# Staggering the score blocks of neighbouring heads across half-steps, with a new job timetable, a fourth position buffer and a single transposed-input buffer

A Trainium2 kernel in raw Bass, reviewed for correctness before it was run.

## The reference

~~~python
import numpy as np
import jax
import jax.numpy as jnp
def _softmax(x, axis=-1):
    return jax.nn.softmax(x, axis=axis)
def _gelu(x):
    return jax.nn.gelu(x, approximate=True)
def _silu(x):
    return jax.nn.silu(x)
def _sigmoid(x):
    return jax.nn.sigmoid(x)
def _layernorm(x, axis=-1, eps=1e-05):
    m = jnp.mean(x, axis=axis, keepdims=True)
    v = jnp.var(x, axis=axis, keepdims=True)
    return (x - m) / jnp.sqrt(v + eps)
def _scatter_add(tgt, idx, src, axis=0):
    return tgt.at[idx].add(src)
def _segment_sum(src, seg, n):
    return jax.ops.segment_sum(src, seg, n)
kernel_name = 'mk_prb_d1_jaxref_r8_bee50d'
def setup_inputs(seed: int=0):
    np.random.seed(seed)
    _w = jnp.asarray
    def _L0_attn_setup():
        import jax, jax.numpy as jnp
        import numpy as np
        import math
        D = 128
        H = 16
        DH = D // H
        def sinusoidal_pe(length, d):
            pos = jnp.arange(length, dtype=jnp.float32)[:, None]
            div = jnp.exp(jnp.arange(0, d, 2, dtype=jnp.float32) * (-math.log(10000.0) / d))
            ang = pos * div
            return jnp.stack([jnp.sin(ang), jnp.cos(ang)], axis=-1).reshape(length, d)
        def _relative_shift(pos_score):
            B, Hh, S1, S2 = pos_score.shape
            padded = jnp.concatenate([jnp.zeros((B, Hh, S1, 1), pos_score.dtype), pos_score], axis=-1)
            padded = padded.reshape(B, Hh, S2 + 1, S1)
            return padded[:, :, 1:].reshape(B, Hh, S1, S2)
        key = jax.random.key(seed)
        ks = jax.random.split(key, 12)
        s = 0.02
        x = jax.random.normal(ks[0], (2, 256, D), dtype=jnp.float32)
        return {'x': x, 'ln_g': jnp.ones((D,), jnp.float32), 'ln_b': jnp.zeros((D,), jnp.float32), 'Wq': jax.random.normal(ks[1], (D, D), jnp.float32) * s, 'bq': jnp.zeros((D,), jnp.float32), 'Wk': jax.random.normal(ks[2], (D, D), jnp.float32) * s, 'bk': jnp.zeros((D,), jnp.float32), 'Wv': jax.random.normal(ks[3], (D, D), jnp.float32) * s, 'bv': jnp.zeros((D,), jnp.float32), 'Wp': jax.random.normal(ks[4], (D, D), jnp.float32) * s, 'Wo': jax.random.normal(ks[5], (D, D), jnp.float32) * s, 'bo': jnp.zeros((D,), jnp.float32), 'u_bias': jax.random.normal(ks[6], (H, DH), jnp.float32) * 0.05, 'v_bias': jax.random.normal(ks[7], (H, DH), jnp.float32) * 0.05}
    _L0_attn_in = _L0_attn_setup()
    def _L0_ffn_setup():
        import jax, jax.numpy as jnp
        import numpy as np
        import math
        D_IN = 128
        FEATURES = (512, 512, 128)
        BATCH, SEQ = (8, 256)
        def _conn_dense(kernel_bool, x):
            w = jnp.where(kernel_bool, jnp.float32(1.0), jnp.float32(-1.0))
            return x @ w
        key = jax.random.key(seed)
        kx, kk0, kk1, kk2 = jax.random.split(key, 4)
        x = jax.random.normal(kx, (BATCH, SEQ, D_IN), dtype=jnp.float32)
        k0 = jax.random.randint(kk0, (2 * D_IN, FEATURES[0]), 0, 2).astype(jnp.bool_)
        k1 = jax.random.randint(kk1, (FEATURES[0], FEATURES[1]), 0, 2).astype(jnp.bool_)
        k2 = jax.random.randint(kk2, (FEATURES[1], FEATURES[2]), 0, 2).astype(jnp.bool_)
        s0 = jnp.asarray(1.0 / math.sqrt(2 * D_IN), dtype=jnp.float32)
        s1 = jnp.asarray(1.0 / math.sqrt(FEATURES[0]), dtype=jnp.float32)
        s2 = jnp.asarray(1.0 / math.sqrt(FEATURES[1]), dtype=jnp.float32)
        return {'x': x, 'k0': k0, 'k1': k1, 'k2': k2, 's0': s0, 's1': s1, 's2': s2}
    _L0_ffn_in = _L0_ffn_setup()
    _d = {'L0_attn_x': _L0_attn_in['x'], 'L0_attn_ln_g': _L0_attn_in['ln_g'], 'L0_attn_ln_b': _L0_attn_in['ln_b'], 'L0_attn_Wq': _L0_attn_in['Wq'], 'L0_attn_bq': _L0_attn_in['bq'], 'L0_attn_Wk': _L0_attn_in['Wk'], 'L0_attn_bk': _L0_attn_in['bk'], 'L0_attn_Wv': _L0_attn_in['Wv'], 'L0_attn_bv': _L0_attn_in['bv'], 'L0_attn_Wp': _L0_attn_in['Wp'], 'L0_attn_Wo': _L0_attn_in['Wo'], 'L0_attn_bo': _L0_attn_in['bo'], 'L0_attn_u_bias': _L0_attn_in['u_bias'], 'L0_attn_v_bias': _L0_attn_in['v_bias'], 'L0_ffn_k0': _L0_ffn_in['k0'], 'L0_ffn_k1': _L0_ffn_in['k1'], 'L0_ffn_k2': _L0_ffn_in['k2'], 'L0_ffn_s0': _L0_ffn_in['s0'], 'L0_ffn_s1': _L0_ffn_in['s1'], 'L0_ffn_s2': _L0_ffn_in['s2']}
    _x0 = _d['L0_attn_x']
    _d['L0_attn_x'] = jax.random.normal(jax.random.fold_in(jax.random.key(seed), 1), (16, 512, 128), dtype=_x0.dtype)
    del _x0
    return _d
def reference(L0_attn_x, L0_attn_ln_g, L0_attn_ln_b, L0_attn_Wq, L0_attn_bq, L0_attn_Wk, L0_attn_bk, L0_attn_Wv, L0_attn_bv, L0_attn_Wp, L0_attn_Wo, L0_attn_bo, L0_attn_u_bias, L0_attn_v_bias, L0_ffn_k0, L0_ffn_k1, L0_ffn_k2, L0_ffn_s0, L0_ffn_s1, L0_ffn_s2):
    def _L0_attn_ref(x, ln_g, ln_b, Wq, bq, Wk, bk, Wv, bv, Wp, Wo, bo, u_bias, v_bias):
        import jax, jax.numpy as jnp
        import numpy as np
        import math
        D = 128
        H = 16
        DH = D // H
        def sinusoidal_pe(length, d):
            pos = jnp.arange(length, dtype=jnp.float32)[:, None]
            div = jnp.exp(jnp.arange(0, d, 2, dtype=jnp.float32) * (-math.log(10000.0) / d))
            ang = pos * div
            return jnp.stack([jnp.sin(ang), jnp.cos(ang)], axis=-1).reshape(length, d)
        def _relative_shift(pos_score):
            B, Hh, S1, S2 = pos_score.shape
            padded = jnp.concatenate([jnp.zeros((B, Hh, S1, 1), pos_score.dtype), pos_score], axis=-1)
            padded = padded.reshape(B, Hh, S2 + 1, S1)
            return padded[:, :, 1:].reshape(B, Hh, S1, S2)
        B, S, Dm = x.shape
        dh = Dm // H
        scale = dh ** (-0.5)
        pe = sinusoidal_pe(S, Dm)
        mu = jnp.mean(x, axis=-1, keepdims=True)
        var = jnp.var(x, axis=-1, keepdims=True)
        xn = (x - mu) / jnp.sqrt(var + 1e-05) * ln_g + ln_b
        q = (xn @ Wq + bq).reshape(B, S, H, dh)
        k = (xn @ Wk + bk).reshape(B, S, H, dh)
        v = (xn @ Wv + bv).reshape(B, S, H, dh)
        p = (pe @ Wp).reshape(S, H, dh)
        content = jnp.einsum('bihd,bjhd->bhij', q + u_bias, k)
        pos = jnp.einsum('bihd,jhd->bhij', q + v_bias, p)
        pos = _relative_shift(pos)
        attn = jax.nn.softmax((content + pos) * scale, axis=-1)
        head = jnp.einsum('bhij,bjhd->bihd', attn, v).reshape(B, S, Dm)
        return head @ Wo + bo
    def _L0_ffn_ref(x, k0, k1, k2, s0, s1, s2):
        import jax, jax.numpy as jnp
        import numpy as np
        import math
        D_IN = 128
        FEATURES = (512, 512, 128)
        BATCH, SEQ = (8, 256)
        def _conn_dense(kernel_bool, x):
            w = jnp.where(kernel_bool, jnp.float32(1.0), jnp.float32(-1.0))
            return x @ w
        h = jnp.concatenate([x, -x], axis=-1)
        h = s0 * _conn_dense(k0, h)
        h = jax.nn.relu(h) * 2
        h = s1 * _conn_dense(k1, h)
        h = jax.nn.relu(h) * 2
        h = s2 * _conn_dense(k2, h)
        return h
    x = L0_attn_x
    xn = _layernorm(x, axis=-1)
    x = x + _L0_attn_ref(xn, L0_attn_ln_g, L0_attn_ln_b, L0_attn_Wq, L0_attn_bq, L0_attn_Wk, L0_attn_bk, L0_attn_Wv, L0_attn_bv, L0_attn_Wp, L0_attn_Wo, L0_attn_bo, L0_attn_u_bias, L0_attn_v_bias) + _L0_ffn_ref(xn, L0_ffn_k0, L0_ffn_k1, L0_ffn_k2, L0_ffn_s0, L0_ffn_s1, L0_ffn_s2)
    return x
_drawn_inputs = setup_inputs
def setup_inputs(seed=0):
    import zlib
    import numpy as np
    out = dict(_drawn_inputs(seed))
    spreads = {'L0_attn_ln_g': (1.0, 0.6),
     'L0_attn_ln_b': (0.0, 0.8),
     'L0_attn_bq': (0.0, 0.8),
     'L0_attn_bk': (0.0, 2.0),
     'L0_attn_bv': (0.0, 0.8),
     'L0_attn_bo': (0.0, 0.333)}
    factors = {'L0_attn_Wq': 8.0,
     'L0_attn_Wk': 8.0,
     'L0_attn_Wv': 8.0,
     'L0_attn_Wp': 8.0,
     'L0_attn_Wo': 5.584,
     'L0_attn_u_bias': 8.0,
     'L0_attn_v_bias': 8.0}
    for name, (base, spread) in spreads.items():
        noise = np.random.default_rng([zlib.crc32(name.encode()), seed]).standard_normal(out[name].shape)
        drawn = base * np.exp(spread * noise) if base else spread * noise
        out[name] = jnp.asarray(drawn.astype(out[name].dtype))
    for name, factor in factors.items():
        out[name] = (out[name] * factor).astype(out[name].dtype)
    return out
~~~

## The kernel before

This version passed the check below.

~~~python
from contextlib import ExitStack
import concourse.bass as bass
from concourse import mybir
ALU = mybir.AluOpType
ACT = mybir.ActivationFunctionType
F32 = mybir.dt.float32
F32R = mybir.dt.float32r
U8 = mybir.dt.uint8
P = 128
EPS = 1e-5
GROUP = 4
ROWS = 26
def attention_mlp(nc, x, consts, stack_w, wp, pe_t, k0, k1, k2, out):
    B, S, D = x.shape
    H, DH = 16, 8
    assert D == P and H * DH == P and S == 512 and k0.shape[1] == S
    NT = S // P
    UNITS = B * H
    GROUPS = H // GROUP
    F1, F2 = k0.shape[1], k1.shape[1]
    C1, C2 = F1 // P, F2 // P
    SCALE = float(DH) ** -0.5
    PITCH = S + 1
    SHIFT_LAG = 3
    CONTENT_LAG = 6
    TURN_H = 2 * CONTENT_LAG + 3
    VALUES_H = TURN_H + 1
    HEADS_SLOT = CONTENT_LAG + 2
    N_X = 4
    N_POS = 3
    N_SC = 6
    N_SHIFT = 6
    N_PT = 4
    N_ACT = 3
    shift = nc.dram_tensor("shift", [N_SHIFT, S * PITCH], F32, kind="Internal").ap()
    heads_d = nc.dram_tensor("heads_d", [(DH + 1) * H, NT, P], F32, kind="Internal").ap()
    with ExitStack() as ctx:
        def sb(name, shape, dt=F32):
            return ctx.enter_context(nc.sbuf_tensor(name, shape, dt))
        def psum(name, shape):
            return ctx.enter_context(nc.psum_tensor(name, shape, F32))
        def sem(name):
            return ctx.enter_context(nc.semaphore(name))
        c_sb = sb("c_sb", [P, consts.shape[1]])
        at = [0]
        def const(width):
            at[0] += width
            return c_sb[:, at[0] - width:at[0]]
        id_sb = const(P)
        cols = const(8)
        G, BB, BO, S0, S1, S2, LOW_Q, LOW_K = (cols[:, i:i + 1] for i in range(8))
        bv_row = const(D)
        w_sb = {n: const(D) for n in ("v", "o")}
        bias_q = const(GROUPS)
        bk_rows = const(GROUPS * DH).rearrange("p (g d) -> p g d", d=DH)
        uk_rows = const(GROUPS * DH).rearrange("p (g d) -> p g d", d=DH)
        u_all = const(D).rearrange("p (h d) -> p h d", d=DH)
        v_all = const(D).rearrange("p (h d) -> p h d", d=DH)
        assert at[0] == consts.shape[1]
        stack_w_sb = sb("stack_w_sb", [P, 2, GROUPS * P])
        wq, wk = stack_w_sb[:, 0, :], stack_w_sb[:, 1, :]
        bias_k = sb("bias_k", [P, GROUPS])
        biased = sb("biased", [P, H, DH])
        by_bias = sb("by_bias", [P, 2, H])
        bk_uk = sb("bk_uk", [P, GROUPS, DH])
        col2 = sb("col2", [P, 2])
        w0 = sb("w0", [P, F1], F32R)
        w1 = sb("w1", [P, C1, F2], F32R)
        w2 = sb("w2", [P, C2, D], F32R)
        half_pow = sb("half_pow", [P, NT])
        x_sb = sb("x_sb", [P, N_X, NT, D])
        x1_sb = sb("x1_sb", [P, NT, D])
        z_sb = sb("z_sb", [P, NT, D])
        stats = sb("stats", [P, 2, NT, 6])
        mv = sb("mv", [P, 2, NT, 2])
        var_eps = sb("var_eps", [P, 2, NT])
        rstd = sb("rstd", [P, 2, NT])
        x1_t = sb("x1_t", [P, 2, 2, S], F32R)
        z_t = sb("z_t", [P, S])
        QS = sb("q_stack", [P, GROUPS, S], F32R)
        KS = sb("k_stack", [P, GROUPS, S], F32R)
        PS = sb("p_stack", [P, GROUPS, S], F32R)
        v_sb = sb("v_sb", [P, 2, NT, H, DH + 1])
        pos_sb = sb("pos_sb", [P, N_POS, NT, PITCH])
        sc_sb = sb("sc_sb", [P, N_SC, NT, S])
        nmax = sb("nmax", [P, N_SC, NT])
        pt_sb = sb("pt_sb", [P, N_PT, S])
        o_sb = sb("o_sb", [P, H, P])
        o_t = sb("o_t", [P, S])
        sums_t = sb("sums_t", [P, S])
        wp_sb, pe_sb = o_t, sums_t
        stage = pt_sb[:, :, :].rearrange("p a c -> p (a c)").bitcast(U8)
        k0_u8 = stage[:, 0:2 * F1].rearrange("p (a n) -> p a n", a=2)
        k1_u8 = stage[:, 2 * F1:2 * F1 + C1 * F2].rearrange("p (a n) -> p a n", a=C1)
        k2_u8 = stage[:, 2 * F1 + C1 * F2:2 * F1 + C1 * F2 + C2 * D].rearrange("p (a n) -> p a n", a=C2)
        act_sb = sb("act_sb", [P, N_ACT, S])
        h1 = sb("h1", [P, C1, 2, S], F32R)
        h2 = sb("h2", [P, C2, 2, S], F32R)
        y_t = sb("y_t", [P, S])
        ps_pos = psum("ps_pos", [P, 2, S])
        ps_con = psum("ps_con", [P, 2, S])
        ps_pt = psum("ps_pt", [P, 2, S])
        ps_av = psum("ps_av", [P, 4, P])
        ps_job = psum("ps_job", [P, S])
        s_w = sem("s_w")
        s_wb = sem("s_wb")
        s_ones = sem("s_ones")
        s_bias = sem("s_bias")
        s_wf = sem("s_wf")
        s_x = [sem(f"s_x{i}") for i in range(N_X)]
        s_chain = sem("s_chain")
        s_pool = sem("s_pool")
        s_st1, s_st2 = sem("s_st1"), sem("s_st2")
        s_rstd = sem("s_rstd")
        s_x1, s_z = sem("s_x1n"), sem("s_z")
        s_job = sem("s_job")
        s_jev = sem("s_jev")
        s_hl = sem("s_hl")
        s_qs, s_ks, s_ps = sem("s_qs"), sem("s_ks"), sem("s_ps")
        s_pos, s_con = sem("s_pos"), sem("s_con")
        s_pe = sem("s_pe")
        s_out_w = [sem(f"s_pout{i}") for i in range(N_POS)]
        s_in = [sem(f"s_in{i}") for i in range(N_SC)]
        s_ttr = sem("s_ttr")
        s_sub = sem("s_sub")
        s_pt = sem("s_pt")
        s_exp = sem("s_exp")
        s_av = sem("s_av")
        s_oev = sem("s_oev")
        s_hw, s_hr = sem("s_hw"), sem("s_hr")
        s_inv = sem("s_inv")
        s_norm = sem("s_norm")
        s_out = sem("s_out")
        ONES = 5
        def wait(eng, s, n):
            if n > 0:
                eng.wait_ge(s, n)
        ORDER = []
        AT = {}
        def add(half, name, b, c=0, many=1):
            AT.setdefault(half, []).append((name, b, c, 0, many))
            for i in range(1, many):
                AT.setdefault(half + i, []).append((name, b, c, i, many))
        START = ((0, "TZ", 0), (1, "QG", 0), (2, "PG", 0), (3, "KG", 0))
        FIRST = ((0, "T1", 0), (0, "V", 0), (1, "QG", 1), (2, "PG", 1), (3, "KG", 1), (4, "QG", 2), (5, "PG", 2),
                 (6, "L0", 0), (7, "KG", 2), (8, "L0", 1), (9, "L0", 2), (10, "L0", 3), (11, "PG", 3),
                 (12, "QG", 3), (13, "L1", 0), (14, "L1", 1), (15, "KG", 3), (18, "L1", 2), (19, "L1", 3),
                 (29, "L2", 0, 2))
        FIRST_NEXT = ((16, "T1", 0), (17, "TZ", 0), (20, "QG", 0), (21, "L0", 0), (22, "V", 0), (23, "KG", 0),
                      (24, "L0", 1), (25, "L0", 2), (26, "L0", 3), (28, "QG", 1))
        LAST = ((27, "WO", 0), (28, "TY", 0))
        THIS = ((0, "L1", 0, 2), (3, "KG", 1), (4, "QG", 2), (5, "L1", 1, 2), (7, "KG", 2), (8, "L1", 2, 2),
                (12, "QG", 3), (13, "L1", 3, 2), (15, "KG", 3), (30, "L2", 0, 2))
        NEXT = ((2, "T1", 0), (17, "TZ", 0), (18, "L0", 0), (20, "QG", 0), (21, "L0", 1), (22, "V", 0),
                (23, "KG", 0), (24, "L0", 2), (25, "L0", 3), (29, "QG", 1))
        for half, name, c in START:
            add(half - 32, name, 0, c)
        for it in range(B + 1):
            for b, todo in ((it - 1, LAST), (it, THIS if it else FIRST), (it + 1, NEXT if it else FIRST_NEXT)):
                for half, name, c, *many in todo if 0 <= b < B else ():
                    add(32 * it + half, name, b, c, *many)
        HALVES = range(-32, 2 * UNITS + 32)
        STEPS = range(-16, UNITS + 16)
        for h in HALVES:
            ORDER += [j[:3] for j in AT.get(h, []) if j[3] == j[4] - 1]
        JOB = {j: i + 1 for i, j in enumerate(ORDER)}
        def parts(h):
            return AT.get(h, [])
        def taken(h):
            return [j[:3] for j in AT.get(h, []) if j[3] == j[4] - 1]
        def job(name, b, c=0):
            return JOB[(name, b, c)] if b >= 0 else 0
        SPLITS = ("T1", "L0", "L1", "QG", "KG", "PG")
        ACTS = {}
        for j in ORDER:
            if j[0] in SPLITS:
                ACTS[j] = len(ACTS)
        STATS_SLOTS, NORM_SLOTS = (6, 8), (7, 10)
        NORMAL_HALF = 2 * (HEADS_SLOT + 2) + 2
        def unit(n, lag):
            return n - lag if 0 <= n - lag < UNITS else None
        def half_of(h, lag):
            k = h - lag
            return divmod(k, 2) if 0 <= k < 2 * UNITS else (None, None)
        def scale_rows(eng, b, k):
            src, dst = ((x_sb[:, b % N_X], x1_sb), (x1_sb, z_sb))[k]
            for t in range(NT):
                last = eng.tensor_scalar(dst[:, t, :], src[:, t, :], mv[:, k, t, 0:1], rstd[:, k, t:t + 1],
                                         ALU.subtract, ALU.mult)
            last.then_inc((s_x1, s_z)[k], 1)
        block = ctx.enter_context(nc.Block())
        @block.sync
        def _(sp):
            def load_x(b):
                wait(sp, s_out, 16 * (b - N_X + 1))
                sp.dma_start(x_sb[:, b % N_X], x[b].rearrange("(p t) d -> p t d", t=NT)) \
                  .then_inc(s_x[b % N_X], 16)
            load_x(0)
            for dst, src in ((c_sb[:, :], consts), (stack_w_sb[:, :, :].rearrange("p a c -> p (a c)"), stack_w),
                             (wp_sb[:, :], wp), (pe_sb[:, :], pe_t)):
                sp.dma_start(dst, src).then_inc(s_w, 16)
            for dst, src in ((k0_u8, k0), (k1_u8, k1), (k2_u8, k2)):
                sp.dma_start(dst, src.rearrange("(a p) n -> p a n", p=P)).then_inc(s_wb, 16)
            load_x(1)
            for n in STEPS:
                it, slot = n // 16, n % 16
                if it >= 2 and slot == 1:
                    sp.wait_ge(s_jev, job("TY", it - 2))
                    sp.dma_start(out[it - 2].rearrange("(p t) d -> p t d", t=NT),
                                 x_sb[:, (it - 2) % N_X]).then_inc(s_out, 16)
                if 0 <= it and it + 2 < B and slot == 4:
                    load_x(it + 2)
                if it >= 1 and slot == HEADS_SLOT:
                    sp.wait_ge(s_oev, 4 * it)
                    for t in range(NT):
                        sp.dma_start(heads_d[:, t, :].rearrange("(d h) c -> d h c", h=H),
                                     o_sb[32 * t:32 * t + DH + 1, :, :]).then_inc(s_hw, 16)
                if it >= 1 and slot == HEADS_SLOT + 2:
                    sp.wait_ge(s_hw, 16 * NT * it)
                    wait(sp, s_job, job("WO", it - 2))
                    if it == 1:
                        sp.wait_ge(s_job, job("PG", 0, GROUPS - 1))
                    wait(sp, s_norm, it - 1)
                    sp.dma_start(o_t[:, :], heads_d[0:P].rearrange("p t c -> p (t c)")).then_inc(s_hr, 16)
                    for d in range(DH):
                        sp.dma_start(sums_t[H * d:H * d + H, :],
                                     heads_d[P:P + H].rearrange("p t c -> p (t c)")).then_inc(s_hr, 16)
                u = unit(n, 0)
                if u is not None:
                    sp.wait_ge(s_pe, 2 * (u + 1))
                    if u >= N_SHIFT:
                        v = u - N_SHIFT
                        sp.wait_ge(s_in[v % N_SC], 16 * (v // N_SC + 1))
                    sp.dma_start(shift[u % N_SHIFT].rearrange("(p c) -> p c", p=P),
                                 pos_sb[:, u % N_POS].rearrange("p t c -> p (t c)")) \
                      .then_inc(s_out_w[u % N_POS], 16)
            sp.wait_ge(s_jev, job("TY", B - 1))
            sp.dma_start(out[B - 1].rearrange("(p t) d -> p t d", t=NT), x_sb[:, (B - 1) % N_X]).then_inc(s_out, 16)
            sp.wait_ge(s_out, 16 * B)
        @block.gpsimd
        def _(pool):
            done = [0]
            def own(ins):
                done[0] += 1
                ins.then_inc(s_pool, 1)
                pool.wait_ge(s_pool, done[0])
            pool.memset(half_pow[:, :], -0.5).then_inc(s_ones, 1)
            pool.memset(pos_sb[:, :, :, 0:1], 0.0).then_inc(s_ones, 1)
            pool.memset(v_sb[:, :, :, :, DH:DH + 1], 1.0).then_inc(s_ones, 1)
            def norm(b, k):
                pool.wait_ge((s_st1, s_st2)[k], b + 1)
                own(pool.tensor_scalar(var_eps[:, k, :], mv[:, k, :, 1], EPS, None, ALU.add))
                own(pool.tensor_tensor(rstd[:, k, :], var_eps[:, k, :], half_pow[:, :], ALU.pow))
                if b == 0:
                    pool.sem_inc(s_rstd, 1)
                else:
                    wait(pool, s_job, job(("T1", "TZ")[k], b - 1))
                    scale_rows(pool, b, k)
            def split(name, b, c):
                k = ACTS[(name, b, c)]
                src = act_sb[:, k % N_ACT, :]
                pool.wait_ge(s_jev, job(name, b, c))
                if name in ("QG", "KG", "PG"):
                    dst, low, ready = {"QG": (QS, LOW_Q, s_qs), "KG": (KS, LOW_K, s_ks),
                                       "PG": (PS, LOW_K, s_ps)}[name]
                    dst = dst[:, c, :]
                    if b > 0:
                        pool.wait_ge(s_con, NT * (H * (b - 1) + GROUP * (c + 1)))
                    own(pool.tensor_tensor(dst, src, low.broadcast_to([P, S]), ALU.mult))
                    pool.tensor_tensor(dst, src, dst.bitcast(F32), ALU.subtract).then_inc(s_hl, 1)
                    pool.wait_ge(s_hl, k + 1)
                    pool.sem_inc(ready, 1)
                else:
                    dst, read = {"T1": (x1_t[:, b % 2], job("L0", b - 2, C1 - 1)),
                                 "L0": (h1[:, c], job("L1", b - 1, C2 - 1)),
                                 "L1": (h2[:, c], job("L2", b - 1))}[name]
                    wait(pool, s_job, read)
                    own(pool.tensor_copy(dst[:, 0, :], src))
                    pool.tensor_tensor(dst[:, 1, :], src, dst[:, 0, :].bitcast(F32), ALU.subtract) \
                        .then_inc(s_hl, 1)
            norm(0, 0)
            norm(0, 1)
            pool.wait_ge(s_ones, ONES)
            for h in HALVES:
                n = h // 2
                it, slot = n // 16, n % 16
                for name, b, c in taken(h):
                    if name in SPLITS:
                        split(name, b, c)
                if it + 2 < B and h % 2 == 0 and slot in NORM_SLOTS:
                    norm(it + 2, NORM_SLOTS.index(slot))
        @block.scalar
        def _(act):
            act.wait_ge(s_w, 64)
            act.wait_ge(s_ones, ONES)
            act.wait_ge(s_bias, 3)
            def take_job(name, b, c):
                k = job(name, b, c)
                if name in ("V", "WO", "TY"):
                    return
                act.wait_ge(s_job, k)
                if name in SPLITS:
                    wait(act, s_hl, ACTS[(name, b, c)] - N_ACT + 1)
                    dst = act_sb[:, ACTS[(name, b, c)] % N_ACT, :]
                if name in ("T1", "PG"):
                    last = act.copy(dst, ps_job[:, :])
                elif name == "TZ":
                    last = act.activation(z_t[:, :].rearrange("d (p t) -> d t p", t=NT),
                                          ps_job[:, :].rearrange("d (t p) -> d t p", t=NT),
                                          ACT.Identity, bias=BB, scale=G)
                elif name in ("QG", "KG"):
                    bias = (bias_q, bias_k)[name == "KG"]
                    last = act.activation(dst, ps_job[:, :], ACT.Identity, bias=bias[:, c:c + 1], scale=1.0)
                elif name in ("L0", "L1"):
                    k = ("L0", "L1").index(name)
                    last = act.activation(dst, ps_job[:, :], ACT.Relu, scale=col2[:, k:k + 1])
                else:
                    wait(act, s_job, job("TY", b - 1))
                    last = act.activation(y_t[:, :], ps_job[:, :], ACT.Identity, bias=BO, scale=S2)
                last.then_inc(s_jev, 1)
            for h in HALVES:
                u, i = half_of(h, 2 * SHIFT_LAG)
                if i == 0:
                    act.wait_ge(s_out_w[u % N_POS], 16 * (u // N_POS + 1))
                    wait(act, s_pt, 2 * (u - N_SC + 1))
                    act.dma_start(sc_sb[:, u % N_SC].rearrange("p t c -> p (t c)"),
                                  shift[u % N_SHIFT, S:S + S * S].rearrange("(p c) -> p c", p=P)) \
                       .then_inc(s_in[u % N_SC], 16)
                u, i = half_of(h, 0)
                if u is not None:
                    act.wait_ge(s_pos, h + 1)
                    if i == 0 and u >= N_POS:
                        act.wait_ge(s_out_w[u % N_POS], 16 * (u // N_POS))
                    act.copy(pos_sb[:, u % N_POS, 2 * i:2 * i + 2, 1:PITCH], ps_pos[:, :, :]).then_inc(s_pe, 1)
                u, i = half_of(h, TURN_H)
                if u is not None:
                    k = 2 * u + i
                    act.wait_ge(s_pt, k + 1)
                    if k == 0:
                        act.wait_ge(s_wf, 1)
                    wait(act, s_av, k - 1)
                    act.activation(pt_sb[:, 2 * i:2 * i + 2, :], ps_pt[:, :, :], ACT.Exp, scale=-1.0) \
                       .then_inc(s_exp, 1)
                for j in taken(h):
                    take_job(*j)
        @block.vector
        def _(dve):
            done = [0]
            def own(ins):
                done[0] += 1
                ins.then_inc(s_chain, 1)
                dve.wait_ge(s_chain, done[0])
            dve.memset(ps_av[:, :, :], 0.0).then_inc(s_ones, 1)
            def norm_stats(b, k):
                src = (x_sb[:, b % N_X], x1_sb[:, :, :])[k]
                if k == 0:
                    dve.wait_ge(s_x[b % N_X], 16 * (b // N_X + 1))
                    wait(dve, s_x1, b)
                else:
                    dve.wait_ge(s_x1, b + 1)
                    wait(dve, s_z, b)
                for t in range(NT):
                    last = dve.bn_stats(stats[:, k, t, :], src[:, t, :])
                own(last)
                for t in range(NT):
                    last = dve.bn_aggr(mv[:, k, t, :], stats[:, k, t, :])
                last.then_inc((s_st1, s_st2)[k], 1)
            def take_job(name, b, c):
                if name not in ("V", "WO", "TY"):
                    return
                dve.wait_ge(s_job, job(name, b, c))
                if name == "V":
                    wait(dve, s_av, 2 * H * (b - 1))
                    last = dve.tensor_tensor(
                        v_sb[:, b % 2, :, :, 0:DH],
                        ps_job[:, :].rearrange("p (j h d) -> p j h d", j=NT, d=DH),
                        bv_row.rearrange("p (h d) -> p h d", d=DH).unsqueeze(1)
                        .broadcast_to([P, NT, H, DH]), ALU.add)
                elif name == "WO":
                    last = dve.tensor_tensor(y_t[:, :], ps_job[:, :], y_t[:, :], ALU.add)
                else:
                    x_out = x_sb[:, b % N_X].rearrange("p t c -> p (t c)")
                    last = dve.tensor_tensor(x_out, ps_job[:, :], x_out, ALU.add)
                last.then_inc(s_jev, 1)
            for k in range(2):
                norm_stats(0, k)
                dve.wait_ge(s_rstd, k + 1)
                scale_rows(dve, 0, k)
            dve.wait_ge(s_w, 64)
            def heads_first(w):
                return w.rearrange("p (h r) -> p h r", r=32)
            for i, (w, by) in enumerate(((wk, u_all), (wp_sb[:, :], v_all))):
                own(dve.tensor_tensor(biased[:, :, :], heads_first(w)[:, :, 0:DH], by, ALU.mult))
                own(dve.reduce_sum(by_bias[:, i, :], biased[:, :, :], axis=mybir.AxisListType.X))
                for r in (ROWS - 2, ROWS - 1):
                    last = dve.tensor_copy(heads_first(w)[:, :, r], by_bias[:, i, :])
                last.then_inc(s_bias, 1)
            own(dve.tensor_tensor(bk_uk[:, :, :], bk_rows, uk_rows, ALU.mult))
            dve.reduce_sum(bias_k[:, :], bk_uk[:, :, :], axis=mybir.AxisListType.X).then_inc(s_bias, 1)
            dve.tensor_scalar(col2[:, 0:2], cols[:, 3:5], 2.0, None, ALU.mult).then_inc(s_ones, 1)
            dve.wait_ge(s_wb, 48)
            half0 = y_t[:, :]
            dve.tensor_scalar(w0[:, :], k0_u8[:, 0, :], 2.0, None, ALU.mult)
            own(dve.tensor_scalar(half0, k0_u8[:, 1, :], 2.0, None, ALU.mult))
            dve.tensor_tensor(w0[:, :], w0[:, :].bitcast(F32), half0, ALU.subtract)
            dve.tensor_scalar(w1[:, :, :], k1_u8, 2.0, -1.0, ALU.mult, ALU.add)
            own(dve.tensor_scalar(w2[:, :, :], k2_u8, 2.0, -1.0, ALU.mult, ALU.add))
            dve.sem_inc(s_wf, 1)
            for h in HALVES:
                n = h // 2
                it, slot = n // 16, n % 16
                m, i = half_of(h, 2 * CONTENT_LAG)
                if m is not None:
                    if i == 0:
                        dve.wait_ge(s_in[m % N_SC], 16 * (m // N_SC + 1))
                    for t in (2 * i, 2 * i + 1):
                        dve.wait_ge(s_con, NT * m + t + 1)
                        dve.tensor_tensor_reduce(sc_sb[:, m % N_SC, t, :], ps_con[:, t % 2, :],
                                                 sc_sb[:, m % N_SC, t, :], -SCALE, 3.4e38, ALU.add, ALU.min,
                                                 nmax[:, m % N_SC, t:t + 1]).then_inc(s_ttr, 1)
                    for t in (2 * i, 2 * i + 1):
                        dve.wait_ge(s_ttr, NT * m + t + 1)
                        dve.tensor_scalar(sc_sb[:, m % N_SC, t, :], sc_sb[:, m % N_SC, t, :],
                                          nmax[:, m % N_SC, t:t + 1], None, ALU.subtract).then_inc(s_sub, 1)
                o, i = half_of(h, VALUES_H)
                if i == 1 and o % 4 == 3:
                    dve.wait_ge(s_av, 2 * (o + 1))
                    wait(dve, s_hw, 16 * NT * (o // H))
                    dve.tensor_copy(o_sb[:, o % H - 3:o % H + 1, :], ps_av[:, :, :]).then_inc(s_oev, 1)
                for j in taken(h):
                    take_job(*j)
                part = h % 32 - NORMAL_HALF
                if it >= 1 and 0 <= part < NT:
                    if part == 0:
                        dve.wait_ge(s_hr, 16 * (DH + 1) * it)
                    cut = slice(part * P, (part + 1) * P)
                    dve.reciprocal(sums_t[:, cut], sums_t[:, cut]).then_inc(s_inv, 1)
                if it >= 1 and part == NT:
                    dve.wait_ge(s_inv, NT * it)
                    dve.tensor_tensor(o_t[:, :], o_t[:, :], sums_t[:, :], ALU.mult).then_inc(s_norm, 1)
                if it + 2 < B and h % 2 == 0 and slot in STATS_SLOTS:
                    norm_stats(it + 2, STATS_SLOTS.index(slot))
        @block.tensor
        def _(pe):
            pe.wait_ge(s_w, 64)
            pe.wait_ge(s_ones, ONES)
            pe.wait_ge(s_bias, 3)
            def job_parts(name, b, c):
                if name == "QG":
                    return [lambda: pe.matmul(ps_job[:, :], wq[:, c * P:(c + 1) * P],
                                              z_t[:, :].rearrange("d (p t) -> d t p", t=NT), start=True, stop=True)]
                if name == "KG":
                    return [lambda: pe.matmul(ps_job[:, :], wk[:, c * P:(c + 1) * P], z_t[:, :],
                                              start=True, stop=True)]
                if name == "PG":
                    return [lambda: pe.matmul(ps_job[:, :], wp_sb[:, c * P:(c + 1) * P], pe_sb[:, :],
                                              start=True, stop=True)]
                if name == "WO":
                    def output():
                        pe.wait_ge(s_norm, b + 1)
                        return pe.matmul(ps_job[:, :], w_sb["o"], o_t[:, :], start=True, stop=True)
                    return [output]
                if name in ("T1", "TZ", "V", "TY"):
                    def block(t):
                        dst, cut = ps_job[:, t * P:(t + 1) * P], slice(t * P, (t + 1) * P)
                        if name == "V":
                            return pe.matmul(dst, z_t[:, cut], w_sb["v"], start=True, stop=True)
                        if name == "TY":
                            return pe.transpose(dst, y_t[:, cut], id_sb)
                        src, ready = ((x1_sb, s_x1), (z_sb, s_z))[name == "TZ"]
                        if t == 0:
                            pe.wait_ge(ready, b + 1)
                        return pe.transpose(dst, src[:, t, :], id_sb)
                    return [lambda t=t: block(t) for t in range(NT)]
                w, src, before = {"L0": (w0, x1_t[:, b % 2].unsqueeze(1), [("T1", b, 0)]),
                                  "L1": (w1, h1, [("L0", b, a) for a in range(C1)]),
                                  "L2": (w2, h2, [("L1", b, a) for a in range(C2)])}[name]
                def product(a, hl):
                    if name == "L0" and b == 0 and c == 0:
                        pe.wait_ge(s_wf, 1)
                    if hl == 0:
                        pe.wait_ge(s_hl, ACTS[before[a]] + 1)
                    lhs = w[:, c * P:(c + 1) * P] if name == "L0" else w[:, a, c * P:(c + 1) * P]
                    return pe.matmul(ps_job[:, :], lhs, src[:, a, hl, :],
                                     start=(a == 0 and hl == 0), stop=(a == len(before) - 1 and hl == 1))
                return [lambda a=a, hl=hl: product(a, hl) for a in range(len(before)) for hl in range(2)]
            def do_job(name, b, c, part, many):
                k, todo = job(name, b, c), job_parts(name, b, c)
                first, end = (-(-len(todo) * i // many) for i in (part, part + 1))
                if part == 0:
                    wait(pe, s_jev, k - 1)
                for i in range(first, end):
                    last = todo[i]()
                if end == len(todo):
                    last.then_inc(s_job, 1)
            def at(u):
                h = u % H
                base = 32 * (h % GROUP)
                return slice(base, base + ROWS), h // GROUP
            def positions(u, t):
                b, (rows, g) = u // H, at(u)
                if t == 0 and u % GROUP == 0:
                    pe.wait_ge(s_qs, GROUPS * b + g + 1)
                    pe.wait_ge(s_ps, g + 1 if b == 0 else GROUPS)
                if t % 2 == 0:
                    wait(pe, s_pe, 2 * u + t // 2)
                ins = pe.matmul(ps_pos[:, t % 2, :], QS[rows, g, t * P:(t + 1) * P], PS[rows, g, :],
                                start=True, stop=True)
                if t % 2 == 1:
                    ins.then_inc(s_pos, 1)
            def content(u, t):
                b, (rows, g) = u // H, at(u)
                if t == 0 and u % GROUP == 0:
                    pe.wait_ge(s_ks, GROUPS * b + g + 1)
                wait(pe, s_ttr, NT * u + t - 1)
                pe.matmul(ps_con[:, t % 2, :], QS[rows, g, t * P:(t + 1) * P], KS[rows, g, :],
                          start=True, stop=True).then_inc(s_con, 1)
            def turn(u, i):
                if i == 0:
                    pe.wait_ge(s_sub, NT * (u + 1))
                wait(pe, s_exp, 2 * u + i)
                for j in (2 * i, 2 * i + 1):
                    for t in range(NT):
                        last = pe.transpose(ps_pt[:, j % 2, t * P:(t + 1) * P],
                                            sc_sb[:, u % N_SC, t, j * P:(j + 1) * P], id_sb)
                last.then_inc(s_pt, 1)
            def values(u, i):
                b, h = u // H, u % H
                if i == 0:
                    if h == 0:
                        pe.wait_ge(s_jev, job("V", b))
                    if h % 4 == 0:
                        wait(pe, s_oev, u // 4)
                pe.wait_ge(s_exp, 2 * u + i + 1)
                for j in (2 * i, 2 * i + 1):
                    for t in range(NT):
                        last = pe.matmul(ps_av[32 * t:32 * t + DH + 1, h % 4, :], v_sb[:, b % 2, j, h, :],
                                         pt_sb[:, j, t * P:(t + 1) * P], start=(j == 0), stop=(j == NT - 1))
                last.then_inc(s_av, 1)
            for half in HALVES:
                u, i = half_of(half, 0)
                m, k = half_of(half, 2 * CONTENT_LAG)
                for t in range(2):
                    if u is not None:
                        positions(u, 2 * i + t)
                    if m is not None:
                        content(m, 2 * k + t)
                u, i = half_of(half, TURN_H)
                if u is not None:
                    turn(u, i)
                u, i = half_of(half, VALUES_H)
                if u is not None:
                    values(u, i)
                for j in parts(half):
                    do_job(*j)
def kernel(**inputs):
    import numpy as np
    import concourse.bacc as bacc
    from concourse.bass_utils import run_bass_kernel_spmd
    D, S, H, DH = 128, 512, 16, 8
    GR = H // GROUP
    def rows_by_dim(a):
        return np.ascontiguousarray(np.asarray(a).reshape(H, DH, D).transpose(1, 0, 2).reshape(D, D))
    def spread(a):
        a = np.asarray(a)
        lead = a.shape[:-1]
        o = np.zeros((*lead, H, 32), a.dtype)
        for piece in range(3):
            o[..., DH * piece:DH * piece + DH] = a.reshape(*lead, H, DH)
        return o.reshape(*lead, H * 32)
    pos = np.arange(S, dtype=np.float32)[:, None]
    div = np.exp(np.arange(0, D, 2, dtype=np.float32) * np.float32(-np.log(10000.0) / D)).astype(np.float32)
    ang = (pos * div).astype(np.float32)
    pe = np.stack([np.sin(ang), np.cos(ang)], axis=-1).reshape(S, D).astype(np.float32)
    g = {k[3:]: np.asarray(v) for k, v in inputs.items()}
    def every(a):
        return np.broadcast_to(np.asarray(a).reshape(1, -1), (D, np.asarray(a).size))
    row = np.arange(D) % 32
    low_q = ((row >= 2 * DH) & (row < 3 * DH)).astype(np.float32).reshape(D, 1)
    low_k = (((row >= DH) & (row < 2 * DH)) | (row == ROWS - 1)).astype(np.float32).reshape(D, 1)
    ones_rows = np.zeros((H, 32), np.float32)
    ones_rows[:, 3 * DH:ROWS] = 1.0
    bias_q = np.where(ones_rows.reshape(-1) > 0, np.float32(1.0), spread(g["attn_bq"].reshape(1, D))[0])
    bk, u = g["attn_bk"].reshape(H, DH), g["attn_u_bias"].reshape(H, DH)
    bk_rows = np.zeros((H, 32, DH), np.float32)
    uk_rows = np.zeros((H, 32, DH), np.float32)
    for r in range(3 * DH):
        bk_rows[:, r, 0] = bk[:, r % DH]
        uk_rows[:, r, 0] = 1.0
    for r in range(3 * DH, ROWS):
        bk_rows[:, r] = bk
        uk_rows[:, r] = u
    def by_row(a):
        return np.ascontiguousarray(np.moveaxis(a.reshape(GR, D, -1), 0, 1)).reshape(D, -1)
    vectors = [g["attn_ln_g"], g["attn_ln_b"], g["attn_bo"], every(g["ffn_s0"])[:, 0], every(g["ffn_s1"])[:, 0],
               every(g["ffn_s2"])[:, 0]]
    consts = np.concatenate(
        [np.eye(D, dtype=np.float32)] + [v.reshape(D, 1) for v in vectors] + [low_q, low_k]
        + [every(g["attn_bv"]), g["attn_Wv"], rows_by_dim(g["attn_Wo"]), by_row(bias_q), by_row(bk_rows),
           by_row(uk_rows), every(g["attn_u_bias"]), every(g["attn_v_bias"])], axis=1)
    data = {
        "x": g["attn_x"], "consts": consts,
        "stack_w": np.concatenate([spread(g["attn_Wq"]), spread(g["attn_Wk"])], axis=1),
        "wp": spread(g["attn_Wp"]), "pe_t": np.ascontiguousarray(pe.T),
        "k0": g["ffn_k0"], "k1": g["ffn_k1"], "k2": g["ffn_k2"],
    }
    nc = bacc.Bacc("TRN2", target_bir_lowering=False, num_devices=1)
    arrays, args = {}, []
    for name, a in data.items():
        a = np.ascontiguousarray(a)
        arrays[f"in_{name}"] = a
        args.append(nc.dram_tensor(f"in_{name}", a.shape, mybir.dt.from_np(a.dtype), kind="ExternalInput").ap())
    out = nc.dram_tensor("out", g["attn_x"].shape, F32, kind="ExternalOutput").ap()
    attention_mlp(nc, *args, out)
    r = run_bass_kernel_spmd(nc, [arrays], core_ids=[0])
    return r.results[0]["out"]
~~~

## The change

Each half-step now takes one 128-row score block from each of two neighbouring heads, instead of two blocks of one head, so that the position and content matmuls of a half fall on four different 32-row groups of the PE array. A head's four blocks therefore spread over four halves, and the semaphore targets come from closed-form counts (`score_halves`, `scored`, `content_end`). The later stages move back by two halves and the projection and MLP jobs get a new timetable. A fourth position slot covers the longer lifetime, paid for by keeping only one copy of `x1_t`.

~~~diff
--- before.py
+++ after.py
@@ -20,15 +20,15 @@
     F1, F2 = k0.shape[1], k1.shape[1]
     C1, C2 = F1 // P, F2 // P
     SCALE = float(DH) ** -0.5
     PITCH = S + 1
-    SHIFT_LAG = 3
+    SHIFT_H = 8
     CONTENT_LAG = 6
-    TURN_H = 2 * CONTENT_LAG + 3
+    TURN_H = 2 * CONTENT_LAG + 5
     VALUES_H = TURN_H + 1
-    HEADS_SLOT = CONTENT_LAG + 2
+    HEADS_SLOT = CONTENT_LAG + 3
     N_X = 4
-    N_POS = 3
+    N_POS = 4
     N_SC = 6
     N_SHIFT = 6
     N_PT = 4
     N_ACT = 3
@@ -74,9 +74,9 @@
         stats = sb("stats", [P, 2, NT, 6])
         mv = sb("mv", [P, 2, NT, 2])
         var_eps = sb("var_eps", [P, 2, NT])
         rstd = sb("rstd", [P, 2, NT])
-        x1_t = sb("x1_t", [P, 2, 2, S], F32R)
+        x1_t = sb("x1_t", [P, 2, S], F32R)
         z_t = sb("z_t", [P, S])
         QS = sb("q_stack", [P, GROUPS, S], F32R)
         KS = sb("k_stack", [P, GROUPS, S], F32R)
         PS = sb("p_stack", [P, GROUPS, S], F32R)
@@ -144,16 +144,16 @@
         START = ((0, "TZ", 0), (1, "QG", 0), (2, "PG", 0), (3, "KG", 0))
         FIRST = ((0, "T1", 0), (0, "V", 0), (1, "QG", 1), (2, "PG", 1), (3, "KG", 1), (4, "QG", 2), (5, "PG", 2),
                  (6, "L0", 0), (7, "KG", 2), (8, "L0", 1), (9, "L0", 2), (10, "L0", 3), (11, "PG", 3),
                  (12, "QG", 3), (13, "L1", 0), (14, "L1", 1), (15, "KG", 3), (18, "L1", 2), (19, "L1", 3),
-                 (29, "L2", 0, 2))
-        FIRST_NEXT = ((16, "T1", 0), (17, "TZ", 0), (20, "QG", 0), (21, "L0", 0), (22, "V", 0), (23, "KG", 0),
-                      (24, "L0", 1), (25, "L0", 2), (26, "L0", 3), (28, "QG", 1))
-        LAST = ((27, "WO", 0), (28, "TY", 0))
-        THIS = ((0, "L1", 0, 2), (3, "KG", 1), (4, "QG", 2), (5, "L1", 1, 2), (7, "KG", 2), (8, "L1", 2, 2),
-                (12, "QG", 3), (13, "L1", 3, 2), (15, "KG", 3), (30, "L2", 0, 2))
-        NEXT = ((2, "T1", 0), (17, "TZ", 0), (18, "L0", 0), (20, "QG", 0), (21, "L0", 1), (22, "V", 0),
-                (23, "KG", 0), (24, "L0", 2), (25, "L0", 3), (29, "QG", 1))
+                 (31, "L2", 0, 2))
+        FIRST_NEXT = ((16, "T1", 0), (17, "TZ", 0), (20, "L0", 0), (21, "L0", 1), (22, "L0", 2), (23, "QG", 0),
+                      (24, "V", 0), (25, "KG", 0), (26, "L0", 3))
+        LAST = ((29, "WO", 0), (30, "TY", 0))
+        THIS = ((1, "QG", 1), (2, "L1", 0, 2), (4, "KG", 1), (5, "L1", 1, 2), (8, "QG", 2), (9, "L1", 2, 2),
+                (12, "L1", 3, 2), (14, "KG", 2), (15, "QG", 3), (16, "KG", 3), (31, "L2", 0, 2))
+        NEXT = ((11, "T1", 0), (17, "TZ", 0), (18, "L0", 0), (19, "L0", 1), (20, "L0", 2), (21, "L0", 3),
+                (23, "QG", 0), (24, "V", 0), (25, "KG", 0))
         for half, name, c in START:
             add(half - 32, name, 0, c)
         for it in range(B + 1):
             for b, todo in ((it - 1, LAST), (it, THIS if it else FIRST), (it + 1, NEXT if it else FIRST_NEXT)):
@@ -181,8 +181,19 @@
             return n - lag if 0 <= n - lag < UNITS else None
         def half_of(h, lag):
             k = h - lag
             return divmod(k, 2) if 0 <= k < 2 * UNITS else (None, None)
+        def blocks(h, lag):
+            u, i = divmod(h - lag, 2)
+            return [(v, t) for v, t in ((u - 1, i + 2), (u, i)) if 0 <= v < UNITS]
+        def content_end(u):
+            return 2 * u + 3 + 2 * CONTENT_LAG
+        def score_halves(h):
+            return min(max(h + 1, 0), 2 * UNITS + 2)
+        def scored(h, lag):
+            k = h - lag
+            return 0 if k < 0 else min(k + 1, 2) + 2 * max(min(k, 2 * UNITS - 1) - 1, 0) \
+                + min(max(k - 2 * UNITS + 1, 0), 2)
         def scale_rows(eng, b, k):
             src, dst = ((x_sb[:, b % N_X], x1_sb), (x1_sb, z_sb))[k]
             for t in range(NT):
                 last = eng.tensor_scalar(dst[:, t, :], src[:, t, :], mv[:, k, t, 0:1], rstd[:, k, t:t + 1],
@@ -224,11 +235,11 @@
                     sp.dma_start(o_t[:, :], heads_d[0:P].rearrange("p t c -> p (t c)")).then_inc(s_hr, 16)
                     for d in range(DH):
                         sp.dma_start(sums_t[H * d:H * d + H, :],
                                      heads_d[P:P + H].rearrange("p t c -> p (t c)")).then_inc(s_hr, 16)
-                u = unit(n, 0)
+                u = unit(n, 1)
                 if u is not None:
-                    sp.wait_ge(s_pe, 2 * (u + 1))
+                    sp.wait_ge(s_pe, score_halves(2 * u + 3))
                     if u >= N_SHIFT:
                         v = u - N_SHIFT
                         sp.wait_ge(s_in[v % N_SC], 16 * (v // N_SC + 1))
                     sp.dma_start(shift[u % N_SHIFT].rearrange("(p c) -> p c", p=P),
@@ -264,15 +275,15 @@
                     dst, low, ready = {"QG": (QS, LOW_Q, s_qs), "KG": (KS, LOW_K, s_ks),
                                        "PG": (PS, LOW_K, s_ps)}[name]
                     dst = dst[:, c, :]
                     if b > 0:
-                        pool.wait_ge(s_con, NT * (H * (b - 1) + GROUP * (c + 1)))
+                        pool.wait_ge(s_con, scored(content_end(H * (b - 1) + GROUP * (c + 1) - 1), 2 * CONTENT_LAG))
                     own(pool.tensor_tensor(dst, src, low.broadcast_to([P, S]), ALU.mult))
                     pool.tensor_tensor(dst, src, dst.bitcast(F32), ALU.subtract).then_inc(s_hl, 1)
                     pool.wait_ge(s_hl, k + 1)
                     pool.sem_inc(ready, 1)
                 else:
-                    dst, read = {"T1": (x1_t[:, b % 2], job("L0", b - 2, C1 - 1)),
+                    dst, read = {"T1": (x1_t[:, :, :], job("L0", b - 1, C1 - 1)),
                                  "L0": (h1[:, c], job("L1", b - 1, C2 - 1)),
                                  "L1": (h2[:, c], job("L2", b - 1))}[name]
                     wait(pool, s_job, read)
                     own(pool.tensor_copy(dst[:, 0, :], src))
@@ -318,21 +329,28 @@
                     wait(act, s_job, job("TY", b - 1))
                     last = act.activation(y_t[:, :], ps_job[:, :], ACT.Identity, bias=BO, scale=S2)
                 last.then_inc(s_jev, 1)
             for h in HALVES:
-                u, i = half_of(h, 2 * SHIFT_LAG)
+                u, i = half_of(h, SHIFT_H)
                 if i == 0:
                     act.wait_ge(s_out_w[u % N_POS], 16 * (u // N_POS + 1))
                     wait(act, s_pt, 2 * (u - N_SC + 1))
                     act.dma_start(sc_sb[:, u % N_SC].rearrange("p t c -> p (t c)"),
                                   shift[u % N_SHIFT, S:S + S * S].rearrange("(p c) -> p c", p=P)) \
                        .then_inc(s_in[u % N_SC], 16)
-                u, i = half_of(h, 0)
-                if u is not None:
-                    act.wait_ge(s_pos, h + 1)
-                    if i == 0 and u >= N_POS:
-                        act.wait_ge(s_out_w[u % N_POS], 16 * (u // N_POS))
-                    act.copy(pos_sb[:, u % N_POS, 2 * i:2 * i + 2, 1:PITCH], ps_pos[:, :, :]).then_inc(s_pe, 1)
+                todo = sorted(blocks(h, 0), key=lambda v: v[0] % N_POS)
+                if todo:
+                    act.wait_ge(s_pos, score_halves(h))
+                    for u, t in todo:
+                        if t == 0 and u >= N_POS:
+                            act.wait_ge(s_out_w[u % N_POS], 16 * (u // N_POS))
+                    to = [pos_sb[:, u % N_POS, t, 1:PITCH] for u, t in todo]
+                    if len(to) == 2:
+                        to = bass.AP(tensor=to[0].tensor, offset=to[0].offset,
+                                     ap=[to[0].ap[0], [to[1].offset - to[0].offset, 2], [1, S]])
+                        act.copy(to, ps_pos[:, :, :]).then_inc(s_pe, 1)
+                    else:
+                        act.copy(to[0], ps_pos[:, 0, :]).then_inc(s_pe, 1)
                 u, i = half_of(h, TURN_H)
                 if u is not None:
                     k = 2 * u + i
                     act.wait_ge(s_pt, k + 1)
@@ -408,21 +426,21 @@
             dve.sem_inc(s_wf, 1)
             for h in HALVES:
                 n = h // 2
                 it, slot = n // 16, n % 16
-                m, i = half_of(h, 2 * CONTENT_LAG)
-                if m is not None:
-                    if i == 0:
+                todo = blocks(h, 2 * CONTENT_LAG)
+                before = scored(h - 1, 2 * CONTENT_LAG)
+                for k, (m, t) in enumerate(todo):
+                    if t == 0:
                         dve.wait_ge(s_in[m % N_SC], 16 * (m // N_SC + 1))
-                    for t in (2 * i, 2 * i + 1):
-                        dve.wait_ge(s_con, NT * m + t + 1)
-                        dve.tensor_tensor_reduce(sc_sb[:, m % N_SC, t, :], ps_con[:, t % 2, :],
-                                                 sc_sb[:, m % N_SC, t, :], -SCALE, 3.4e38, ALU.add, ALU.min,
-                                                 nmax[:, m % N_SC, t:t + 1]).then_inc(s_ttr, 1)
-                    for t in (2 * i, 2 * i + 1):
-                        dve.wait_ge(s_ttr, NT * m + t + 1)
-                        dve.tensor_scalar(sc_sb[:, m % N_SC, t, :], sc_sb[:, m % N_SC, t, :],
-                                          nmax[:, m % N_SC, t:t + 1], None, ALU.subtract).then_inc(s_sub, 1)
+                    dve.wait_ge(s_con, before + k + 1)
+                    dve.tensor_tensor_reduce(sc_sb[:, m % N_SC, t, :], ps_con[:, k, :],
+                                             sc_sb[:, m % N_SC, t, :], -SCALE, 3.4e38, ALU.add, ALU.min,
+                                             nmax[:, m % N_SC, t:t + 1]).then_inc(s_ttr, 1)
+                for k, (m, t) in enumerate(todo):
+                    dve.wait_ge(s_ttr, before + k + 1)
+                    dve.tensor_scalar(sc_sb[:, m % N_SC, t, :], sc_sb[:, m % N_SC, t, :],
+                                      nmax[:, m % N_SC, t:t + 1], None, ALU.subtract).then_inc(s_sub, 1)
                 o, i = half_of(h, VALUES_H)
                 if i == 1 and o % 4 == 3:
                     dve.wait_ge(s_av, 2 * (o + 1))
                     wait(dve, s_hw, 16 * NT * (o // H))
@@ -471,9 +489,9 @@
                         if t == 0:
                             pe.wait_ge(ready, b + 1)
                         return pe.transpose(dst, src[:, t, :], id_sb)
                     return [lambda t=t: block(t) for t in range(NT)]
-                w, src, before = {"L0": (w0, x1_t[:, b % 2].unsqueeze(1), [("T1", b, 0)]),
+                w, src, before = {"L0": (w0, x1_t[:, :, :].unsqueeze(1), [("T1", b, 0)]),
                                   "L1": (w1, h1, [("L0", b, a) for a in range(C1)]),
                                   "L2": (w2, h2, [("L1", b, a) for a in range(C2)])}[name]
                 def product(a, hl):
                     if name == "L0" and b == 0 and c == 0:
@@ -496,29 +514,27 @@
             def at(u):
                 h = u % H
                 base = 32 * (h % GROUP)
                 return slice(base, base + ROWS), h // GROUP
-            def positions(u, t):
+            def positions(u, t, bank, last):
                 b, (rows, g) = u // H, at(u)
                 if t == 0 and u % GROUP == 0:
                     pe.wait_ge(s_qs, GROUPS * b + g + 1)
                     pe.wait_ge(s_ps, g + 1 if b == 0 else GROUPS)
-                if t % 2 == 0:
-                    wait(pe, s_pe, 2 * u + t // 2)
-                ins = pe.matmul(ps_pos[:, t % 2, :], QS[rows, g, t * P:(t + 1) * P], PS[rows, g, :],
+                ins = pe.matmul(ps_pos[:, bank, :], QS[rows, g, t * P:(t + 1) * P], PS[rows, g, :],
                                 start=True, stop=True)
-                if t % 2 == 1:
+                if last:
                     ins.then_inc(s_pos, 1)
-            def content(u, t):
+            def content(u, t, bank, before):
                 b, (rows, g) = u // H, at(u)
                 if t == 0 and u % GROUP == 0:
                     pe.wait_ge(s_ks, GROUPS * b + g + 1)
-                wait(pe, s_ttr, NT * u + t - 1)
-                pe.matmul(ps_con[:, t % 2, :], QS[rows, g, t * P:(t + 1) * P], KS[rows, g, :],
+                wait(pe, s_ttr, before)
+                pe.matmul(ps_con[:, bank, :], QS[rows, g, t * P:(t + 1) * P], KS[rows, g, :],
                           start=True, stop=True).then_inc(s_con, 1)
             def turn(u, i):
                 if i == 0:
-                    pe.wait_ge(s_sub, NT * (u + 1))
+                    pe.wait_ge(s_sub, scored(content_end(u) - 1, 2 * CONTENT_LAG) + 1)
                 wait(pe, s_exp, 2 * u + i)
                 for j in (2 * i, 2 * i + 1):
                     for t in range(NT):
                         last = pe.transpose(ps_pt[:, j % 2, t * P:(t + 1) * P],
@@ -537,23 +553,26 @@
                         last = pe.matmul(ps_av[32 * t:32 * t + DH + 1, h % 4, :], v_sb[:, b % 2, j, h, :],
                                          pt_sb[:, j, t * P:(t + 1) * P], start=(j == 0), stop=(j == NT - 1))
                 last.then_inc(s_av, 1)
             for half in HALVES:
-                u, i = half_of(half, 0)
-                m, k = half_of(half, 2 * CONTENT_LAG)
-                for t in range(2):
-                    if u is not None:
-                        positions(u, 2 * i + t)
-                    if m is not None:
-                        content(m, 2 * k + t)
+                pos, con = blocks(half, 0), blocks(half, 2 * CONTENT_LAG)
+                bank = {v: k for k, v in enumerate(sorted(pos, key=lambda v: v[0] % N_POS))}
+                if pos:
+                    wait(pe, s_pe, score_halves(half - 1))
+                for k in range(2):
+                    if k < len(pos):
+                        positions(*pos[k], bank[pos[k]], k == len(pos) - 1)
+                    if k < len(con):
+                        first = k == 0 and len(blocks(half - 1, 2 * CONTENT_LAG)) == 2
+                        content(*con[k], k, scored(half - 1, 2 * CONTENT_LAG) - first)
                 u, i = half_of(half, TURN_H)
                 if u is not None:
                     turn(u, i)
+                for j in parts(half):
+                    do_job(*j)
                 u, i = half_of(half, VALUES_H)
                 if u is not None:
                     values(u, i)
-                for j in parts(half):
-                    do_job(*j)
 def kernel(**inputs):
     import numpy as np
     import concourse.bacc as bacc
     from concourse.bass_utils import run_bass_kernel_spmd
~~~

## The check

The check is the build for the chip, then a run in the instruction-level simulator with its race detector on. The run must end, and the outputs must be finite and agree with the reference within bounds. The ways it can end:

A. it passes
B. a data race: two accesses to the same memory (SBUF, PSUM or DRAM) that nothing orders, a PSUM bank conflict among them
C. a semaphore race: a wait that different increments can meet, or an increment or clear that is not ordered with a wait and can change what the wait sees
D. deadlock or hang: instructions wait on each other for ever, whether the build finds the cycle, the simulator stops, or the run times out
E. NaN or inf turns up in an output or on the way
F. wrong values: finite, but they differ from the reference by more than the check allows
G. a read of memory that was never written or still holds another tile's data, or an access out of bounds
H. the build refuses the kernel: no space, an operand or instruction that the hardware rules do not allow, or a check of the builder such as low-precision accumulation
I. the chip stops the program with an error

## The review, before the run

**Block order and counts.** `blocks(h, lag)` gives unit u its blocks t=0..3 at halves 2u..2u+3.
- There is one block at halves 0, 1, 512 and 513, and two in between. That makes 514 halves, matching `2 * UNITS + 2`.
- `scored` gives 1, 2, 4, … 1022, 1023, 1024, which is 4·256.
- `content_end(u)` maps to 4u+6, which covers (u,3) and (u+1,1).
- `turn` waits for 4u+5. The fifth block after 4u is exactly (u,3), and for u=255 the wait is 1024.

**ps_pos.** PE and ScalarE sort by the same key, `v[0] % N_POS`, so banks and destinations agree when u%4==0 reverses the pair. PE waits `score_halves(half - 1)` on `s_pe`; ScalarE waits `score_halves(h)` on `s_pos`. Single-block halves use bank 0 on both sides.

**The hand-built AP.** The step is 2·513, or 14·513 = 7182 when slots 0 and 3 pair. The last element is 513+1+7182+511 = 8207, inside a row of 8208. Slots 1 and 2 may be in a DMA, but the written bytes are disjoint. The old kernel's four unordered, interleaved `heads_d` writes suggest that strided regions are compared exactly.

**ps_con.** Bank 0 waits for the first block of the previous half (`- first`), bank 1 for both. After a one-block half, all of it is awaited. VectorE reads `ps_con[:, k, :]` at `before + k + 1`, in the same order.

**pos_sb and shift.** The store waits for half 2u+3. Slot reuse at half 2u waits for the store of u-4. The reload at half 2u+8 sees that store's semaphore before u+4 can be stored, so each `s_out_w` has one DMA in flight.

**sc_sb.** The reload of slot u%6 waits for turn(u-6), issued at half 2u+6, before ScalarE's half 2u+8.

**QS and KS reuse.** Group c of the previous batch ends at relative half 8c-11.
- QG runs at -9, 1, 8, 15, against a window of [8c-11, 8c).
- KG runs at -7, 4, 14, 16, against [8c-11, 8c+12).

Every job falls inside its window.

**Timetable.** Every job occurs once per batch, PG in batch 0 alone.
- Two-part jobs (2–3, 5–6, 9–10, 12–13, 31–32) have no other `ps_job` user between their parts.
- TZ at 17 follows KG 3 at 16, so `z_t` is free.
- L2 at 31 follows TY at 30, so `y_t` is free.
- L0 of the next batch at 18 follows L1 3.

**x1_t, single copy.** The T1 split waits `job("L0", b - 1, C1 - 1)`. That job is at half 21 or 26 of the earlier iteration, or 10 against T1 at 16 in the first.

**Deadlock.** Jobs now precede `values`.
- VectorE's `ps_av` copies fall at relative halves 1, 9, 17 and 25. The PE jobs there need only work from earlier halves.
- Pool's `norm(2, 0)` at half 14 waits for T1(1) at PE half 16. KG 3 and T1 need only finished splits (three `act_sb` slots), so PE arrives.
- Head stores follow the copy at half 17. Normalisation ends at half 28 and WO is at 29.
- The tail is WO 541 and TY 542, within 544.

**Numerics and reads.** The arithmetic is unchanged. Column 0 of all four position slots is zeroed.

**Least trusted: SBUF space.** `pos_sb` grows by 8208 B and `x1_t` shrinks by 4096. The sum is about 212,024 B per partition. The Trainium skill's SBUF page gives 224 KiB less 16 KiB, or 212,992. Even padding each tensor to 128 B gives about 212,864. It fits narrowly, and small built-in constants could use the rest.

A 0.86, B 0.03, C 0.01, D 0.03, E 0.005, F 0.015, G 0.01, H 0.035, I 0.005

Forecast: A

## The result

The version passed the check. It also gave the right result on a Trainium2 chip.

## An earlier try

An earlier version of this change failed with a data race:

~~~text
PsumBankConflict: PSUM bank conflict (core 0): PE WRITE(ps_con) and the earlier DVE READ(ps_con) both use PSUM bank 2, partitions 0-31, and nothing orders them: the earlier instruction is DVE instruction #59 and engine PE is only synchronized with DVE instructions through #58. Two engines may not access one 2048-byte PSUM bank within the same 32-partition quadrant at the same time, reads included and whether or not their bytes overlap (here partitions 0-127 on DVE and 0-127 on PE): the bank is one single-ported RAM per partition and the hardware does not arbitrate. On trn2 the NEFF runs to completion and NRT reports TRAINIUM_NC_ERROR_TYPE_PSUM_COLLISION (NRT_EXEC_COMPLETED_WITH_ERR, code 1004), a colliding read can return corrupted data and a colliding Activation or DVE write is mostly dropped; measured for every pairing of a PE write, an Activation read or write and a DVE read or write in one block, clean across quadrants and across banks. Order the two with a semaphore wait, or put them on different banks. (neuron-cc's scheduler fences such pairs, in a pass concourse does not run; Tile serializes the accesses to each PSUM bank.)
[cut]
~~~

From that version to this one:

~~~diff
--- before.py
+++ after.py
@@ -528,7 +528,7 @@
                 b, (rows, g) = u // H, at(u)
                 if t == 0 and u % GROUP == 0:
                     pe.wait_ge(s_ks, GROUPS * b + g + 1)
-                wait(pe, s_ttr, before - (1 - bank))
+                wait(pe, s_ttr, before)
                 pe.matmul(ps_con[:, bank, :], QS[rows, g, t * P:(t + 1) * P], KS[rows, g, :],
                           start=True, stop=True).then_inc(s_con, 1)
             def turn(u, i):
@@ -562,7 +562,8 @@
                     if k < len(pos):
                         positions(*pos[k], bank[pos[k]], k == len(pos) - 1)
                     if k < len(con):
-                        content(*con[k], k, scored(half - 1, 2 * CONTENT_LAG))
+                        first = k == 0 and len(blocks(half - 1, 2 * CONTENT_LAG)) == 2
+                        content(*con[k], k, scored(half - 1, 2 * CONTENT_LAG) - first)
                 u, i = half_of(half, TURN_H)
                 if u is not None:
                     turn(u, i)
~~~

## Why

**The content banks, where the earlier try failed.** PE writes `ps_con[:, bank, :]`, VectorE reads it in `tensor_tensor_reduce`, and PE may write the bank again only after that read.

With lag 12, halves 12 and 13 hold one block each, (0,0) and (0,1), both in bank 0. Two-block halves run from 14 to 523, and 524 and 525 again hold one each.

The earlier try waited `before - (1 - bank)`. At half 13 `before` is 1 and the bank is 0, so the target was 0 and `wait` emitted nothing. PE could overwrite bank 0 while VectorE still read block (0,0).

The message fits that trip. `ps_con` follows the two banks of `ps_pos`, so its bank 0 is bank 2. Numbered from 1, with waits and `sem_inc` left out, VectorE issues 57 instructions before half 0: 1 memset, 24 for batch 0's norms, 11 for the biases and `col2`, 5 for the weights, 16 for `norm_stats(1, k)`. The V job is then 58 and the reduce of (0,0) is 59. PE is ordered behind V by `wait(pe, s_jev, k - 1)` and behind nothing later. The numbering rule is inferred.

The formula was also one short at half 14 (1 where 2 is needed) and half 525 (1022 where 1023 is needed); no message shows those trips. Now `first` is subtracted only when `len(blocks(half - 1, 2 * CONTENT_LAG)) == 2`, and the targets there are 1, 2 and 1023. Half 524 follows a full half and rightly waits for 1021.

**Turn.** Blocks of two heads interleave, so count 4u+4 is block (u+1,0) and 4u+5 is (u,3). The line `scored(content_end(u) - 1, 2 * CONTENT_LAG) + 1` gives 4u+5, and 1024 for u=255. For u below 255 the old `NT * (u + 1)` would stand for (u+1,0), one short of the last subtraction of u; the `s_ttr` waits of `content` in the same half already place PE behind that subtraction, so no failure from it is shown (not run).

**Position pairs.** PE chooses the bank and ScalarE the destination with the same key, `v[0] % N_POS`. When u is a multiple of 4 the pair is reversed on both sides. Plain block order on one engine alone would swap two heads' rows (not run).

**One `x1_t`.** The split of T1 waits for `job("L0", b - 1, C1 - 1)`. Leaving `b - 2` would make this wait name the wrong batch, though the split's `s_jev` wait for T1 itself already follows batch b-1's reads in PE's job order (not run).

**Jobs before `values`.** VectorE copies `ps_av` at halves 1, 9, 17 and 25 of each 32, and waits there for the `values` that PE now issues after its jobs. Each of those halves has at most one job. Its predecessor was evacuated by ScalarE or, for V at 24, by VectorE before half 25. A second job behind a VectorE-evacuated one in such a half would close a cycle (not run).

**Space.** The tensors total 212,024 B per partition. Keeping both copies of `x1_t` would make 216,120 (not run), above the about 208 KiB that the Trainium skill's page "SBUF — State Buffer" leaves after the DMA scratch.

The evidence does not settle whether the change is faster, or which of the other waits are strictly needed. Only the `ps_con` wait has a failing run.

## On a chip

The version gave the right result on a Trainium2 chip, so the simulator's values are confirmed for that run; nothing shown gives speed or repeated runs. The Trainium skill's PSUM page says that the hardware does not arbitrate a bank collision and ends with status 1004, so the order on `ps_con` rests on the `s_ttr` wait in the code.

## The review in hindsight

The forecast was right. The deciding step is in the `ps_con` paragraph: "After a one-block half, all of it is awaited." That is exactly the case the earlier try had wrong, and the review read the `first` term correctly. The `turn` count of 4u+5, the matching sort keys and the reuse windows for QS and KS were also worked out and agree with the code.

One real flaw is in the ranking. The review named SBUF space as the place that deserves the least trust, on the guess that "small built-in constants could use the rest", although its own sum fitted. The start-up and tail halves of `ps_con`, where a one-term slip did produce a bank conflict at start-up, got one sentence and no numbers. Writing out the targets for halves 13, 14 and 525 would have shown how narrow that place was.

## What to carry to other kernels

When work is staggered so that the first and last steps hold fewer items, evaluate every semaphore target on those short steps, not only in the steady state. A target derived from "bank 0 was the first of two" is one too low after a step with a single item, and the result can be a write into a PSUM bank that is still being read. When items of two streams interleave, recount which item each semaphore value stands for before reusing an old formula.
